# A change to a kernel

A Trainium2 kernel in raw Bass. Each change is traced through the code before it is run; then its result is given, and at the end why.

## The inputs

From the reference program:

~~~python
kernel_name = 'mk_macaron_d1_jaxref_r8_d6fcc6'
~~~

The reference program's inputs, by name, type and shape:

~~~text
L0_attn_x: float32 [32, 256, 128]
L0_attn_Wq: float32 [128, 128]
L0_attn_bq: float32 [128]
L0_attn_Wk: float32 [128, 128]
L0_attn_bk: float32 [128]
L0_attn_Wv: float32 [128, 128]
L0_attn_bv: float32 [128]
L0_attn_Wo: float32 [128, 128]
L0_attn_bo: float32 [128]
L0_attn_phase_modulators: float32 [16, 16]
L0_attn_interference_weights: float32 [16]
L0_ffn_cn_w1: float32 [128, 128]
L0_ffn_cn_b1: float32 [128]
L0_ffn_cn_w2: float32 [128, 64]
L0_ffn_cn_b2: float32 [64]
L0_ffn_cn_w3: float32 [64, 32]
L0_ffn_cn_b3: float32 [32]
L0_ffn_cn_w4: float32 [32, 1]
L0_ffn_cn_b4: float32 [1]
L0_ffn_gc_w1: float32 [128, 64]
L0_ffn_gc_b1: float32 [64]
L0_ffn_gc_w2: float32 [64, 32]
L0_ffn_gc_b2: float32 [32]
L0_ffn_gc_w3: float32 [32, 1]
L0_ffn_gc_b3: float32 [1]
L0_ffn_adaptive_range: float32 [1]
~~~

## The kernel

This version passes the check below. Parts that the changes do not touch are left out, as marked.

~~~python
from contextlib import ExitStack
import numpy as np
import concourse.bass as bass
from concourse import mybir
ALU = mybir.AluOpType
ACT = mybir.ActivationFunctionType
AX = mybir.AxisListType
F32 = mybir.dt.float32
I32 = mybir.dt.int32
P = 128
BATCH, SEQ = 32, 256
TOKENS = BATCH * SEQ
TILES = TOKENS // P
HEADS, HD, WL = 16, 8, 16
GROUPS, HPG = 4, 4
STRIP = 32
QUADS, BPQ = BATCH // 4, 4
QTOK = BPQ * SEQ
BANK = 512
SCALE = 1.0 / np.sqrt(HD)
KERR = 2.7e-18 * 1000000.0
LN_EPS = 1e-5
CYCLES = 3
EXACT_ONE_BOUND = 2.4e-4 / KERR
ROW_NORM2 = 129.0
_WIDTHS = [
# ... lines 27 to 32 left out
_EARLY_WIDTHS = [("wq", P), ("wk", P), ("bq", P), ("bk", P), ("iw", WL), ("pm", HEADS * WL)]
def _columns(widths):
    table, at = {}, 0
    for name, width in widths:
        table[name] = (at, width)
        at += width
    return table, at
COL, PARAM_COLS = _columns(_WIDTHS)
EARLY, EARLY_COLS = _columns(_EARLY_WIDTHS)
GQ, GK, GV, GBV, GKB, GQB = 0, P, 2 * P, 2 * P + STRIP, 2 * P + 2 * STRIP, 2 * P + 2 * STRIP + HPG
GCOLS = GQB + 1
def col(params, name, k=0, n=None):
    a, w = COL[name] if name in COL else EARLY[name]
    return params[:, a + k:a + k + (w if n is None else n)]
class Store:
    pass
def load_phase(nc, s, x_in, params_in, early_in, groups_in):
    with ExitStack() as ctx:
        def sem(name):
            return ctx.enter_context(nc.semaphore(name))
        params_loaded, early_loaded, groups_loaded = sem("params_loaded"), sem("early_loaded"), sem("groups_loaded")
        ones_set, squares_ready, sums_ready = sem("ones_set"), sem("squares_ready"), sem("sums_ready")
        angle_ready, sine_ready, step = sem("angle_ready"), sem("sine_ready"), sem("load_step")
        early = ctx.enter_context(nc.sbuf_tensor("early", [P, EARLY_COLS], F32))
        scratch = ctx.enter_context(nc.sbuf_tensor("guard_scratch", [P, 5 * P], F32))
        angle = ctx.enter_context(nc.sbuf_tensor("guard_angle", [P, 3, HEADS * WL], F32))
        turns = ctx.enter_context(nc.sbuf_tensor("guard_turns", [P, HEADS * WL], I32))
        tops = ctx.enter_context(nc.sbuf_tensor("guard_tops", [P, 4], F32))
        psum = ctx.enter_context(nc.psum_tensor("guard_psum", [P, BANK], F32))
        block = ctx.enter_context(nc.Block())
        x_tiles = x_in.rearrange("b (u p) f -> p (b u) f", p=P)
        @block.sync
        def _(sp):
            sp.dma_start(early[:], early_in).then_inc(early_loaded, 16)
            sp.dma_start(s.params[:], params_in).then_inc(params_loaded, 16)
            for c in range(s.x_chunks):
                n = TILES // s.x_chunks
                sp.dma_start(s.x[:, c * n:(c + 1) * n, :], x_tiles[:, c * n:(c + 1) * n, :]).then_inc(s.x_loaded[c], 16)
            sp.dma_start(s.groups[:], groups_in).then_inc(groups_loaded, 16)
            sp.wait_ge(groups_loaded, 16)
        @block.vector
        def _(dve):
            nc.vector.memset(scratch[:, 0:P], 1.0).then_inc(ones_set, 1)
            nc.vector.memset(s.eps[:], LN_EPS).then_inc(ones_set, 1)
            dve.wait_ge(early_loaded, 16)
            for k, name in enumerate(("wq", "wk", "bq", "bk")):
                ins = nc.vector.tensor_tensor(scratch[:, (k + 1) * P:(k + 2) * P], col(early, name),
                                              col(early, name), ALU.mult)
            ins.then_inc(squares_ready, 1)
            pm = col(early, "pm")
            nc.vector.tensor_scalar(angle[:, 0, :], pm, 1.0 / np.pi, 0.5, ALU.mult, ALU.add).then_inc(step, 1)
            dve.wait_ge(step, 1)
            nc.vector.tensor_copy(turns[:], angle[:, 0, :]).then_inc(step, 1)
            dve.wait_ge(step, 2)
            nc.vector.tensor_copy(angle[:, 1, :], turns[:]).then_inc(step, 1)
            dve.wait_ge(step, 3)
            hi = 3.140625
            nc.vector.scalar_tensor_tensor(out=angle[:, 0, :], in0=angle[:, 1, :], scalar=-hi, in1=pm,
                                           op0=ALU.mult, op1=ALU.add).then_inc(step, 1)
            dve.wait_ge(step, 4)
            nc.vector.scalar_tensor_tensor(out=angle[:, 2, :], in0=angle[:, 1, :], scalar=-(np.pi - hi),
                                           in1=angle[:, 0, :], op0=ALU.mult, op1=ALU.add).then_inc(step, 1)
            dve.wait_ge(step, 5)
            nc.vector.tensor_scalar(angle[:, 0, :], angle[:, 2, :], np.pi / 2, None, ALU.add).then_inc(angle_ready, 1)
            dve.wait_ge(sums_ready, 1)
            dve.wait_ge(squares_ready, 1)
            for k in range(2):
                nc.vector.tensor_scalar(scratch[:, (k + 1) * P:(k + 2) * P], psum[:, k * P:(k + 1) * P],
                                        2 * ROW_NORM2, None, ALU.mult).then_inc(step, 1)
            dve.wait_ge(step, 7)
            for k in range(2):
                nc.vector.scalar_tensor_tensor(out=scratch[:, (k + 3) * P:(k + 4) * P],
                                               in0=scratch[:, (k + 3) * P:(k + 4) * P], scalar=2.0,
                                               in1=scratch[:, (k + 1) * P:(k + 2) * P],
                                               op0=ALU.mult, op1=ALU.add).then_inc(step, 1)
            dve.wait_ge(step, 9)
            nc.vector.tensor_reduce(tops[:, 0:2], scratch[:, 3 * P:5 * P].rearrange("p (a b) -> p a b", a=2),
                                    AX.X, ALU.max).then_inc(step, 1)
            dve.wait_ge(step, 10)
            nc.vector.tensor_scalar(tops[:, 2:3], tops[:, 0:1], tops[:, 1:2], HD * HD * SCALE * SCALE,
                                    ALU.mult, ALU.mult).then_inc(step, 1)
            dve.wait_ge(step, 11)
            nc.vector.tensor_scalar(s.cos_is_one[:], tops[0:1, 2:3], EXACT_ONE_BOUND, None, ALU.is_le).then_inc(step, 1)
            dve.wait_ge(sine_ready, 1)
            nc.vector.scalar_tensor_tensor(out=s.chan_scale[:], in0=angle[:, 1, :], scalar=SCALE, in1=angle[:, 1, :],
                                           op0=ALU.mult, op1=ALU.mult).then_inc(step, 1)
            nc.vector.tensor_scalar(s.iw16[:], col(early, "iw"), 1.0 / WL, None, ALU.mult).then_inc(step, 1)
            dve.wait_ge(params_loaded, 16)
            ar = col(s.params, "arange")
            nc.vector.tensor_scalar(s.ffn_consts[:, 0:1], ar, 0.3, None, ALU.mult).then_inc(step, 1)
            nc.vector.tensor_scalar(s.ffn_consts[:, 1:2], ar, 0.7, None, ALU.mult).then_inc(step, 1)
            nc.vector.tensor_scalar(s.ffn_consts[:, 2:3], col(s.params, "b4"), 0.5, None, ALU.mult).then_inc(step, 1)
            nc.vector.tensor_scalar(s.ffn_consts[:, 3:4], col(s.params, "gb3"), 0.5, None, ALU.mult).then_inc(step, 1)
            dve.wait_ge(step, 18)
        @block.tensor
        def _(pe):
            pe.wait_ge(ones_set, 2)
            pe.wait_ge(squares_ready, 1)
            nc.tensor.matmul(psum[:, 0:2 * P], scratch[:, 0:P], scratch[:, P:3 * P], start=True,
                             stop=True).then_inc(sums_ready, 1)
        @block.scalar
        def _(act):
            act.wait_ge(angle_ready, 1)
            nc.scalar.activation(angle[:, 1, :], angle[:, 0, :], ACT.Sin).then_inc(sine_ready, 1)
            act.wait_ge(sine_ready, 1)
ST = 16
STEPS = CYCLES * TILES // ST
NORM_GROUPS = TILES // 8
class Norm:
    def __init__(self, nc, ctx, s, tag, psum, bank, keep=None):
        def sem(name):
            return ctx.enter_context(nc.semaphore(f"{name}_{tag}"))
        def sb(name, shape):
            return ctx.enter_context(nc.sbuf_tensor(f"{name}_{tag}", shape, F32))
        self.nc, self.s = nc, s
        self.stats_ready, self.moments_ready, self.std_ready = sem("stats_ready"), sem("moments_ready"), sem("std_ready")
        self.rstd_ready, self.scalars_ready = sem("rstd_ready"), sem("scalars_ready")
        self.normed_ready, self.turned_ready, self.ft_ready = sem("normed_ready"), sem("turned_ready"), sem("ft_ready")
        self.stats, self.moments = sb("ln_stats", [P, 8, 6]), sb("ln_moments", [P, TILES, 2])
        self.std, self.rstd = sb("ln_std", [P, TILES]), sb("ln_rstd", [P, TILES])
        self.shift = sb("ln_shift", [P, TILES])
        self.held = NORM_GROUPS if keep is not None else 2
        self.normed = keep if keep is not None else sb("ln_normed", [P, 16, P])
        self.psum, self.bank = psum, bank
    def moments_of(self, dve, g):
        nc = self.nc
        if g:
            dve.wait_ge(self.moments_ready, 8 * g)
        for k in range(8):
            nc.vector.bn_stats(self.stats[:, k, :], self.s.x[:, 8 * g + k, :]).then_inc(self.stats_ready, 1)
        for k in range(8):
            dve.wait_ge(self.stats_ready, 8 * g + k + 1)
            nc.vector.bn_aggr(self.moments[:, 8 * g + k, :], self.stats[:, k, :]).then_inc(self.moments_ready, 1)
    def root(self, act, g):
        act.wait_ge(self.moments_ready, 8 * g + 8)
        self.nc.scalar.activation(self.std[:, 8 * g:8 * g + 8], self.moments[:, 8 * g:8 * g + 8, 1], ACT.Sqrt,
                                  bias=self.s.eps[:]).then_inc(self.std_ready, 1)
    def scalars(self, dve, g):
        t = slice(8 * g, 8 * g + 8)
        dve.wait_ge(self.std_ready, g + 1)
        self.nc.vector.reciprocal(self.rstd[:, t], self.std[:, t]).then_inc(self.rstd_ready, 1)
        dve.wait_ge(self.rstd_ready, g + 1)
        self.nc.vector.scalar_tensor_tensor(out=self.shift[:, t], in0=self.moments[:, t, 0], scalar=-1.0,
                                            in1=self.rstd[:, t], op0=ALU.mult, op1=ALU.mult
                                            ).then_inc(self.scalars_ready, 1)
    def normalise(self, pool, g):
        pool.wait_ge(self.scalars_ready, g + 1)
        if g >= self.held:
            pool.wait_ge(self.turned_ready, g - 1)
        for k in range(8):
            t = 8 * g + k
            ins = self.nc.gpsimd.tensor_scalar(self.normed[:, 8 * (g % self.held) + k, :], self.s.x[:, t, :], self.rstd[:, t:t + 1],
                                               self.shift[:, t:t + 1], ALU.mult, ALU.add)
        ins.then_inc(self.normed_ready, 1)
    def turn(self, pe, g):
        pe.wait_ge(self.normed_ready, g + 1)
        if g >= 2:
            pe.wait_ge(self.ft_ready, g - 1)
        for k in range(8):
            b = self.bank + 2 * (g % 2) + k // 4
            ins = self.nc.tensor.transpose(self.psum[:, b, (k % 4) * P:(k % 4 + 1) * P], self.normed[:, 8 * (g % self.held) + k, :],
                                           col(self.s.params, "ident"))
        ins.then_inc(self.turned_ready, 1)
    def put(self, act, g, sums=None):
        act.wait_ge(self.turned_ready, g + 1)
        b = self.bank + 2 * (g % 2)
        n = 2 * BANK
        if sums is None:
            ins = self.nc.scalar.copy(self.s.ft[:, g * n:(g + 1) * n], self.psum[:, b:b + 2, :].rearrange("p a q -> p (a q)"))
        else:
            for k in range(4):
                q = slice((k % 2) * SEQ, (k % 2 + 1) * SEQ)
                ins = self.nc.scalar.activation(self.s.ft[:, g * n + k * SEQ:g * n + (k + 1) * SEQ],
                                                self.psum[:, b + k // 2, q], ACT.Identity,
                                                accum_out=sums[:, 4 * g + k:4 * g + k + 1])
        ins.then_inc(self.ft_ready, 1)
def norm_phase(nc, s, tag, normed, wait_load):
    with ExitStack() as ctx:
        psum = ctx.enter_context(nc.psum_tensor(f"ln_psum_{tag}", [P, 4, BANK], F32))
        norm = Norm(nc, ctx, s, tag, psum, 0, normed)
        block = ctx.enter_context(nc.Block())
        @block.vector
        def _(dve):
            for g in range(NORM_GROUPS + 1):
                if g < NORM_GROUPS:
                    if wait_load:
                        dve.wait_ge(s.x_loaded[g * s.x_chunks // NORM_GROUPS], 16)
                    norm.moments_of(dve, g)
                if g:
                    norm.scalars(dve, g - 1)
        @block.scalar
        def _(act):
            for g in range(NORM_GROUPS + 2):
                if g < NORM_GROUPS:
                    norm.root(act, g)
                if g >= 2:
                    norm.put(act, g - 2, s.row_sums)
            act.wait_ge(norm.ft_ready, NORM_GROUPS)
        @block.gpsimd
        def _(pool):
            for g in range(NORM_GROUPS):
                norm.normalise(pool, g)
        @block.tensor
        def _(pe):
            for g in range(NORM_GROUPS):
                norm.turn(pe, g)
def ffn_phase(nc, s, tag, normed, out):
    with ExitStack() as ctx:
        def sem(name):
            return ctx.enter_context(nc.semaphore(f"{name}_{tag}"))
        def sb(name, shape):
            return ctx.enter_context(nc.sbuf_tensor(f"{name}_{tag}", shape, F32))
# ... lines 245 to 247 left out
        coef_ready, prod_ready, rows_ready, rows_kept = (sem("coef_ready"), sem("prod_ready"), sem("rows_ready"),
                                                         sem("rows_kept"))
        turned_ready, ft_ready, half_added, x_ready, stored = (sem("turned_ready"), sem("ft_ready"), sem("half_added"),
                                                               sem("x_ready"), sem("stored"))
        g1, g2, gt, base = (sb("gc_h1", [P, BATCH]), sb("gc_h2", [P, BATCH]), sb("gc_tanh", [P, BATCH]),
                            sb("gc_base", [P, BATCH]))
        h1, h2, h3 = sb("h1", [P, 4, BANK]), sb("h2", [P, 2, BANK]), sb("h3", [P, BANK])
        th, coef = sb("th", [P, 4 * ST]), sb("coef", [P, ST])
        prod, fresh, halves = sb("prod", [P, ST, P]), sb("fresh", [P, ST, P]), sb("halves", [P, ST, P])
        halved = sem("halved")
        psum = ctx.enter_context(nc.psum_tensor(f"ffn_psum_{tag}", [P, 8, BANK], F32))
        L1, L2, L3, L4, TURN = 0, 2, 4, 5, 6
        norm = Norm(nc, ctx, s, tag + "_next", psum, 2) if out is None else None
        block = ctx.enter_context(nc.Block())
        p = s.params
        def chunk_cols(t, c, n=1):
            return bass.ds((t % 4) * (4 * BANK) + c * BANK, n * BANK)
        def iterations(eng, body, context_layer=None):
            for t in range(4):
                body(t, 0, t, False)
                if context_layer is not None and t < 3:
                    context_layer(t)
            for t in range(4, 7):
                body(t, 0, 3, True)
            with eng.Fori(7, STEPS) as t:
                body(t, 0, 3, True)
            for t in range(STEPS, STEPS + 3):
                body(t, t - STEPS + 1, 3, False)
        @block.tensor
        def _(pe):
            def context_layer(k):
                if k:
                    pe.wait_ge(g_act, k)
                w, rows, hidden = (("gw1", P, s.row_sums), ("gw2", 64, g1), ("gw3", STRIP, g2))[k]
                nc.tensor.matmul(psum[0:(64, STRIP, P)[k], TURN + k % 2, 0:BATCH], col(p, w)[0:rows, :],
                                 hidden[0:rows, :], start=True, stop=True).then_inc(g_mm, 1)
            def turn(t, half):
                if half == 0:
                    pe.wait_ge(rows_ready, t - 3)
                if not isinstance(t, int) or t > 4 or half:
                    pe.wait_ge(ft_ready, (t - 4) * 2 + half)
                for k in range(8):
                    ins = nc.tensor.transpose(psum[:, TURN + k // 4, (k % 4) * P:(k % 4 + 1) * P],
                                              fresh[:, half * 8 + k, :], col(p, "ident"))
                ins.then_inc(turned_ready, 1)
            def body(t, lo, hi, turns):
                if turns:
                    turn(t, 0)
                if hi >= 3:
                    u = t - 3
                    pe.wait_ge(h3_ready, u + 1)
                    if not (isinstance(t, int) and t == 3):
                        pe.wait_ge(tanh_ready, u)
                    for r in range(4):
                        ins = nc.tensor.matmul(psum[:, L4, 0:ST].rearrange("p (c r) -> p c r", r=4)[:, :, r],
                                               h3[:, r * P:(r + 1) * P], col(p, "w4"), start=(r == 0), stop=(r == 3),
                                               skip_group_check=True)
                    ins.then_inc(l4_ready, 1)
                if lo <= 2 <= hi:
                    pe.wait_ge(h2_ready, t - 1)
                    for c in range(4):
                        ins = nc.tensor.matmul(psum[STRIP * c:STRIP * (c + 1), L3, :],
                                               col(p, "w3", (c % 2) * STRIP, STRIP), h2[:, c // 2, :], start=True, stop=True)
                    ins.then_inc(l3_ready, 1)
                if turns:
                    turn(t, 1)
                if lo <= 1 <= hi:
                    pe.wait_ge(h1_ready, t * 2)
                    for c in range(4):
                        ins = nc.tensor.matmul(psum[64 * (c % 2):64 * (c % 2) + 64, L2 + c // 2, :], col(p, "w2"),
                                               h1[:, c, :], start=True, stop=True)
                    ins.then_inc(l2_ready, 1)
                if lo <= 0:
                    for c in range(4):
                        if turns and c % 2 == 0:
                            pe.wait_ge(ft_ready, (t - 4) * 2 + c // 2 + 1)
                        if c >= 2:
                            pe.wait_ge(h1_ready, t * 2 + 1)
                        ins = nc.tensor.matmul(psum[:, L1 + c % 2, :], col(p, "w1"), s.ft[:, chunk_cols(t, c)],
                                               start=True, stop=True)
                        if c % 2:
                            ins.then_inc(l1_ready, 1)
            iterations(pe, body, context_layer)
            if norm:
                for g in range(NORM_GROUPS):
                    norm.turn(pe, g)
        @block.scalar
        def _(act):
            def context_layer(k):
                act.wait_ge(g_mm, k + 1)
                dst, rows, func, bias, scale = (
                    (g1, 64, ACT.Gelu, col(p, "gb1"), 1.0 / SEQ),
                    (g2, STRIP, ACT.Gelu, col(p, "gb2"), 1.0),
                    (gt, P, ACT.Tanh, s.ffn_consts[:, 3:4], 0.5))[k]
                nc.scalar.activation(dst[0:rows, :], psum[0:rows, TURN + k % 2, 0:BATCH], func, bias=bias[0:rows, :],
                                     scale=scale).then_inc(g_act, 1)
            def put(t, half):
                act.wait_ge(turned_ready, (t - 4) * 2 + half + 1)
                nc.scalar.copy(s.ft[:, chunk_cols(t, 2 * half, 2)],
                               psum[:, TURN:TURN + 2, :].rearrange("p a q -> p (a q)")).then_inc(ft_ready, 1)
            def body(t, lo, hi, turns):
                if turns:
                    put(t, 0)
                if hi >= 3:
                    u = t - 3
                    act.wait_ge(l4_ready, u + 1)
                    if not isinstance(t, int) or u >= 4:
                        act.wait_ge(coef_ready, u - 3)
                    nc.scalar.activation(th[:, bass.ds((u % 4) * ST, ST)], psum[:, L4, 0:ST], ACT.Tanh, bias=s.ffn_consts[:, 2:3],
                                         scale=0.5).then_inc(tanh_ready, 1)
                if lo <= 2 <= hi:
                    act.wait_ge(l3_ready, t - 1)
                    nc.scalar.activation(h3[:], psum[:, L3, :], ACT.Gelu, bias=col(p, "b3")).then_inc(h3_ready, 1)
                if turns:
                    put(t, 1)
                if lo <= 1 <= hi:
                    act.wait_ge(l2_ready, t)
                    nc.scalar.activation(h2[:], psum[:, L2:L2 + 2, :], ACT.Gelu, bias=col(p, "b2")).then_inc(h2_ready, 1)
                if lo <= 0:
                    for k in range(2):
                        act.wait_ge(l1_ready, t * 2 + k + 1)
                        nc.scalar.activation(h1[:, 2 * k:2 * k + 2, :], psum[:, L1:L1 + 2, :], ACT.Gelu,
                                             bias=col(p, "b1")).then_inc(h1_ready, 1)
            iterations(act, body, context_layer)
            if norm:
                for g in range(NORM_GROUPS + 2):
                    if g < NORM_GROUPS:
                        norm.root(act, g)
                    if g >= 2:
                        norm.put(act, g - 2)
                act.wait_ge(norm.ft_ready, NORM_GROUPS)
        @block.gpsimd
        def _(pool):
            def keep(u):
                nc.gpsimd.tensor_copy(normed[:, bass.ds((u % 4) * ST, ST), :], fresh[:]).then_inc(rows_kept, 1)
            with pool.Fori(0, STEPS - 8) as u:
                pool.wait_ge(rows_ready, u + 1)
                keep(u)
            for k in range(4):
                pool.wait_ge(rows_ready, STEPS - 8 + k + 1)
                if k:
                    pool.wait_ge(half_added, k)
                nc.gpsimd.tensor_scalar(halves[:], fresh[:], 0.5, 1.0, ALU.mult, ALU.mult).then_inc(halved, 1)
                keep(STEPS - 8 + k)
                pool.wait_ge(halved, k + 1)
                xs = s.x[:, k * ST:(k + 1) * ST, :]
                nc.gpsimd.tensor_tensor(xs, xs, halves[:], ALU.add).then_inc(half_added, 1)
            if norm:
                for g in range(NORM_GROUPS):
                    norm.normalise(pool, g)
        @block.vector
        def _(dve):
            dve.wait_ge(g_act, 3)
            nc.vector.tensor_scalar(base[:], gt[:], s.ffn_consts[:, 1:2], 0.1, ALU.mult, ALU.add).then_inc(base_ready, 1)
            dve.wait_ge(base_ready, 1)
            def product(u, first):
                dve.wait_ge(tanh_ready, u + 1)
                if not first:
                    dve.wait_ge(prod_ready, u)
                batches = base[:, bass.ds((u % 4) * (ST // 2), ST // 2)].rearrange("p (b o) -> p b o", o=1)
                nc.vector.scalar_tensor_tensor(out=coef[:].rearrange("p (b o) -> p b o", o=2),
                                               in0=th[:, bass.ds((u % 4) * ST, ST)].rearrange("p (b o) -> p b o", o=2),
                                               scalar=s.ffn_consts[:, 0:1],
                                               in1=batches.to_broadcast([P, ST // 2, 2]),
                                               op0=ALU.mult, op1=ALU.add).then_inc(coef_ready, 1)
                dve.wait_ge(coef_ready, u + 1)
                nc.vector.tensor_tensor(prod[:], normed[:, bass.ds((u % 4) * ST, ST), :],
                                        coef[:].rearrange("p (t o) -> p t o", o=1).to_broadcast([P, ST, P]),
                                        ALU.mult).then_inc(prod_ready, 1)
                dve.wait_ge(prod_ready, u + 1)
            TWIST = ((0, 2, ALU.add), (1, 3, ALU.subtract), (2, 0, ALU.subtract), (3, 1, ALU.add))
            def cycle(u, first):
                product(u, first)
                if not first:
                    dve.wait_ge(rows_kept, u)
                    dve.wait_ge(turned_ready, u * 2)
                for dst, src, op in TWIST:
                    ins = nc.vector.tensor_tensor(fresh[:, :, dst * STRIP:(dst + 1) * STRIP],
                                                  normed[:, bass.ds((u % 4) * ST, ST), dst * STRIP:(dst + 1) * STRIP],
                                                  prod[:, :, src * STRIP:(src + 1) * STRIP], op)
                ins.then_inc(rows_ready, 1)
            cycle(0, True)
            with dve.Fori(1, STEPS - 4) as u:
                cycle(u, False)
            def last_cycle(u, k):
                if k == 0:
                    dve.wait_ge(rows_kept, STEPS - 4)
                xs = s.x[:, k * ST:(k + 1) * ST, :]
                product(u, False)
                dve.wait_ge(half_added, k + 1)
                for dst, src, op in TWIST:
                    part = xs[:, :, dst * STRIP:(dst + 1) * STRIP]
                    ins = nc.vector.scalar_tensor_tensor(out=part, in0=prod[:, :, src * STRIP:(src + 1) * STRIP],
                                                         scalar=(0.5 if op == ALU.add else -0.5), in1=part,
                                                         op0=ALU.mult, op1=ALU.add)
                ins.then_inc(x_ready, 1)
            for k in range(4):
                last_cycle(STEPS - 4 + k, k)
                if norm:
                    dve.wait_ge(x_ready, k + 1)
                    for g in (2 * k, 2 * k + 1):
                        norm.moments_of(dve, g)
                        if g:
                            norm.scalars(dve, g - 1)
            if norm:
                norm.scalars(dve, NORM_GROUPS - 1)
        @block.sync
        def _(sp):
            if out is None:
                sp.wait_ge(x_ready, 4)
            else:
                out_tiles = out.rearrange("b (u p) f -> p (b u) f", p=P)
                for k in range(4):
                    sp.wait_ge(x_ready, k + 1)
                    sp.dma_start(out_tiles[:, k * ST:(k + 1) * ST, :], s.x[:, k * ST:(k + 1) * ST, :]).then_inc(stored, 16)
                sp.wait_ge(stored, 16 * 4)
N_CELLS = HPG * WL // 2
BODIES = QUADS * GROUPS
# ... lines 466 to 484 left out
PROLOGUE = ([("k", 0), ("k", 1), ("q", 0), ("q", 1), ("v", 0), ("v", 1)] +
            [("nat", (n // 4, n % 4)) for n in range(16)] + [("peak", 0), ("peak", 1)] +
            [("st", (j, b)) for j in range(3) for b in range(4)])
UNITS_FIRST = sum(len(c) for c in cells(True, False))
UNITS = sum(len(c) for c in cells(False, False))
assert len(PROLOGUE) % 4 == 0 and UNITS_FIRST % 4 == 0 and UNITS % 4 == 0
V_AT = [u for c in cells(False, False) for u in c].index(("v", 1)) + 1
V_AT_FIRST = [u for c in cells(True, False) for u in c].index(("v", 1)) + 1
def units_before(i):
    if isinstance(i, int) and i == 0:
        return len(PROLOGUE)
    return (i - 1) * UNITS + (len(PROLOGUE) + UNITS_FIRST)
def attention_phase(nc, s):
    with ExitStack() as ctx:
        def sem(name):
            return ctx.enter_context(nc.semaphore(name))
        def sb(name, shape):
            return ctx.enter_context(nc.sbuf_tensor(name, shape, F32))
        staged = sem("staged")
        work_ready, work_used = sem("work_ready"), sem("work_used")
# ... lines 505 to 510 left out
        rows = sb("rows", [P, QTOK])
        gp = sb("gp", [P, GCOLS])
# ... lines 513 to 525 left out
        psum = ctx.enter_context(nc.psum_tensor("att_psum", [P, 8, BANK], F32))
        PV = 4
        block = ctx.enter_context(nc.Block())
        p = s.params
        gv = v_next[:].rearrange("p b k j s -> p (b k) j s")
        def body_loop(eng, body):
            body(0, True, False)
            with eng.Fori(1, BODIES - 1) as i:
                body(i, False, False)
            body(BODIES - 1, False, True)
        def taken(eng):
            return eng.If(eng.value_load(s.cos_is_one[0:1, 0:1], min_val=0, max_val=1) == 1)
        @block.gpsimd
        def _(pool):
            with taken(pool):
                def stage(i, used):
                    if used is not None:
                        pool.wait_ge(work_used, used)
                    nc.gpsimd.tensor_copy(gp[:], s.groups[:, bass.ds((i % GROUPS) * GCOLS, GCOLS)]).then_inc(staged, 1)
                    nc.gpsimd.tensor_copy(rows[:], s.ft[:, bass.ds((i // GROUPS) * QTOK, QTOK)]).then_inc(staged, 1)
                stage(0, None)
                stage(1, PROLOGUE.index(("v", 1)) + 1)
                nc.gpsimd.tensor_tensor(s.x[:], s.x[:], col(p, "bo").rearrange("p (o f) -> p o f", o=1)
                                        .to_broadcast([P, TILES, P]), ALU.add).then_inc(bias_added, 1)
                stage(2, units_before(0) + V_AT_FIRST)
                with pool.Fori(3, BODIES) as i:
                    stage(i, units_before(i - 2) + V_AT)
        @block.scalar
        def _(act):
            with taken(act):
                scale = act.alloc_register("channel_scale")
                def head(i, j):
                    act.wait_ge(work_used, units_before(i) + (4 if j == HPG - 1 else 4 * (j + 1) - 12))
                    for w in range(WL):
                        m = i * N_CELLS + j * (WL // 2) + w // 2
                        if w % 2 == 0 and not (isinstance(i, int) and i == 0 and j == 0 and w < 4):
                            act.wait_ge(pv_ready, m - 1)
                        act.reg_load(scale, s.chan_scale[0:1, bass.ds((i % GROUPS) * (HPG * WL) + j * WL + w, 1)]
                                     .bitcast(I32))
                        nc.scalar.activation(ex[:, w % 4].rearrange("p b k q -> p (b k q)"),
                                             st[:, j].rearrange("p b q -> p (b q)"), ACT.Exp,
                                             scale=scale).then_inc(exp_done, 1)
                def body(i, first, last):
                    for j in range(HPG):
                        head(i, j)
                body_loop(act, body)
        @block.tensor
        def _(pe):
            with taken(pe):
                def short(kind, k, n, slot, body_i):
                    if not isinstance(n, int) or n >= 4:
                        pe.wait_ge(work_used, n - 3)
                    bank = psum[:, slot, :]
                    if kind == "k" and k == 0:
                        pe.wait_ge(staged, (body_i + 1) * 2 + 2)
                    if kind in ("k", "q"):
                        w = gp[:, GK:GK + P] if kind == "k" else gp[:, GQ:GQ + P]
# ... lines 583 to 587 left out
                    elif kind == "nat":
                        b, j = k
                        if j == 0 and b == 0:
                            pe.wait_ge(work_used, n - 2)
                        for qc in range(2):
                            ins = nc.tensor.matmul(bank[:, qc * SEQ:(qc + 1) * SEQ], qs[:, b, qc * P:(qc + 1) * P],
                                                   km[:, j, b, :], start=(qc == 0), stop=(qc == 1), skip_group_check=True)
                    elif kind == "peak":
                        pe.wait_ge(work_used, n - k)
                        for t in range(4):
                            ins = nc.tensor.transpose(bank[:, t * P:(t + 1) * P], peak[:, 2 * k + t // 2, t % 2, :],
                                                      col(p, "ident"))
                    elif kind == "st":
                        j, b = k
                        if (j, b) == (0, 0):
                            pe.wait_ge(work_used, n)
                        for kc in range(2):
                            ins = nc.tensor.matmul(bank[:, kc * SEQ:(kc + 1) * SEQ], km[:, j, b, kc * P:(kc + 1) * P],
# ... lines 606 to 611 left out
                    elif kind == "wo":
                        if k == 0:
                            pe.wait_ge(work_used, n)
                            pe.wait_ge(wo_staged, body_i)
                        for t in range(4):
# ... lines 617 to 636 left out
                def body(i, first, last):
                    n0, u = units_before(i), 0
                    for c, plan in enumerate(cells(first, last)):
                        for kind, k in plan:
                            short(kind, k, n0 + u, u % 4, i)
                            u += 1
                        pv(i, c)
                body_loop(pe, body)
                n0 = units_before(BODIES - 1) + 8
                for u, (kind, k) in enumerate([("turn", 0), ("turn", 1), ("wo", 0), ("wo", 1)]):
                    short(kind, k, n0 + u, u % 4, BODIES)
        @block.vector
        def _(dve):
            with taken(dve):
                nc.vector.memset(v_next[:], 0.0).then_inc(zeros_set, 1)
                nc.vector.memset(peak[:], 0.0).then_inc(zeros_set, 1)
                dve.wait_ge(zeros_set, 2)
                nc.vector.memset(v_next[:, :, :, :, HD:HD + 1], 1.0).then_inc(zeros_set, 1)
                dve.wait_ge(zeros_set, 3)
                def evacuate(kind, k, n, slot, i):
                    dve.wait_ge(work_ready, n + 1)
# ... lines 658 to 675 left out
                    elif kind == "peak":
                        dve.wait_ge(work_used, n - 18 - k)
                        two = qs[:, 2 * k:2 * k + 2, :]
                        ins = nc.vector.tensor_tensor(two, two, bank.rearrange("p (b q) -> p b q", b=2), ALU.add)
# ... lines 680 to 691 left out
                    elif kind == "wo":
                        tile0 = ((i - 1) // GROUPS) * (2 * BPQ) + 4 * k
                        cols = s.x[:, bass.ds(tile0, 4), :]
                        dve.wait_ge(bias_added, 1)
                        dve.wait_ge(work_used, n - 8)
                        ins = nc.vector.tensor_tensor(cols, cols, bank.rearrange("p (t f) -> p t f", t=4), ALU.add)
                    ins.then_inc(work_used, 1)
                def post(i, j):
                    n = (i * HPG + j) * 4
# ... lines 701 to 709 left out
                    dve.wait_ge(post_step, n + 3)
                    nc.vector.tensor_reduce(att[:, :, j * HD:(j + 1) * HD], weighed[:], AX.X, ALU.add).then_inc(post_step, 1)
                for n, (kind, k) in enumerate(PROLOGUE):
                    evacuate(kind, k, n, n % 4, -1)
                def body(i, first, last):
                    n0, u = units_before(i), 0
                    if first:
                        dve.wait_ge(work_used, PROLOGUE.index(("v", 1)) + 1)
                        nc.vector.tensor_copy(v_now[:], v_next[:]).then_inc(v_ready, 1)
                    for c, plan in enumerate(cells(first, last)):
# ... lines 720 to 727 left out
                        if c == N_CELLS - 1 and not last:
                            dve.wait_ge(work_used, n0 + u - 30)
                            nc.vector.tensor_copy(v_now[:], v_next[:]).then_inc(v_ready, 1)
                        if pair == 0 and not (first and c == 0):
# ... lines 732 to 739 left out
                def stage_wo(i):
                    nc.vector.tensor_copy(wo_now[:], p[0:STRIP, bass.ds(COL["wo"][0] + ((i - 1) % GROUPS) * P, P)]
                                          ).then_inc(wo_staged, 1)
# ... lines 743 to 748 left out
def attention_general_phase(nc, s):
    with ExitStack() as ctx:
        def sem(name):
            return ctx.enter_context(nc.semaphore(name))
        def sb(name, shape, dt=F32):
            return ctx.enter_context(nc.sbuf_tensor(name, shape, dt))
# ... lines 755 to 760 left out
        rows, gp = sb("g_rows", [P, SEQ]), sb("g_params", [P, GCOLS])
# ... lines 762 to 770 left out
        psum = ctx.enter_context(nc.psum_tensor("g_psum", [P, 8, BANK], F32))
        KQ, V, QK, PT, OUT, AT, RES = 0, 1, 2, 3, 4, 5, 7
        block = ctx.enter_context(nc.Block())
        p = s.params
        def loops(eng, head, channel, head_end, batch_end):
            flag = eng.value_load(s.cos_is_one[0:1, 0:1], min_val=0, max_val=1)
            with eng.If(flag == 0):
                with eng.Fori(0, BATCH) as b:
                    with eng.Fori(0, HEADS) as h:
                        n = b * HEADS + h
                        head(b, h, n)
                        with eng.Fori(0, WL) as w:
                            channel(h, w, b * (HEADS * WL) + h * WL + w)
                        head_end(b, h, n)
                    batch_end(b)
        def nothing(*_):
            pass
        @block.vector
        def _(dve):
            def done():
                nc.vector.drain()
# ... lines 792 to 808 left out
            def channel(h, w, r):
# ... lines 810 to 840 left out
                for a in range(2):
                    nc.vector.scalar_tensor_tensor(out=mix[:, a, :], in0=e[:, a, :], scalar=gain[:, 1, a:a + 1],
                                                   in1=mix[:, a, :], op0=ALU.mult, op1=ALU.add).then_inc(g_mixed, 1)
                done()
            def head_end(b, h, n):
                dve.wait_ge(g_turned, n + 1)
                nc.vector.tensor_copy(probs[:], psum[:, PT, :].rearrange("p (a q) -> p a q", a=2)).then_inc(g_probs, 1)
                dve.wait_ge(g_heads_out, n + 1)
                nc.vector.tensor_copy(att[:, :, bass.ds(h * HD, HD)],
                                      psum[:, OUT, 0:2 * HD].rearrange("p (a d) -> p a d", a=2)).then_inc(g_head_in, 1)
            def batch_end(b):
                dve.wait_ge(g_att_turned, b + 1)
                for a in range(2):
                    nc.vector.tensor_copy(att_t[:, a], psum[0:STRIP, AT + a, :].rearrange("p (g q) -> p g q", g=GROUPS)
                                          ).then_inc(g_att_in, 1)
                cols = s.x[:, bass.ds(b * 2, 2), :]
                nc.vector.tensor_tensor(cols, cols, col(p, "bo").rearrange("p (o f) -> p o f", o=1)
                                        .to_broadcast([P, 2, P]), ALU.add)
                done()
                dve.wait_ge(g_result, b + 1)
                nc.vector.tensor_tensor(cols, cols, psum[:, RES, 0:2 * P].rearrange("p (a f) -> p a f", a=2),
                                        ALU.add).then_inc(g_added, 1)
            loops(dve, head, channel, head_end, batch_end)
        @block.scalar
        def _(act):
            def channel(h, w, r):
                act.wait_ge(g_angles, r + 1)
                nc.scalar.activation(sine[:], angle[:], ACT.Sin).then_inc(g_sines, 1)
                act.wait_ge(g_shifted, r + 1)
                for a in range(2):
                    nc.scalar.activation(e[:, a, :], x[:, a, :], ACT.Exp, bias=negmax[:, a:a + 1],
                                         accum_out=total[:, a:a + 1]).then_inc(g_exps, 1)
            loops(act, nothing, channel, nothing, nothing)
        @block.tensor
        def _(pe):
            def head(b, h, n):
                pe.wait_ge(g_staged, n * 2 + 2)
                nc.tensor.matmul(psum[:, KQ, 0:SEQ], gp[:, GK:GK + P], rows[:], start=True, stop=False,
                                 skip_group_check=True)
                nc.tensor.matmul(psum[:, KQ, SEQ:2 * SEQ], gp[:, GQ:GQ + P], rows[:], start=False, stop=True,
                                 skip_group_check=True)
                for k in range(2):
                    ins = nc.tensor.matmul(psum[:, V, k * STRIP:(k + 1) * STRIP], rows[:, k * P:(k + 1) * P],
                                           gp[:, GV:GV + STRIP], start=(k == 0), stop=(k == 1), skip_group_check=True)
                ins.then_inc(g_projected, 1)
                pe.wait_ge(g_operands, n * 3 + 3)
                for a in range(2):
                    ins = nc.tensor.matmul(psum[:, QK, a * SEQ:(a + 1) * SEQ], qs[:, a * P:(a + 1) * P], km[:],
                                           start=(a == 0), stop=(a == 1), skip_group_check=True)
                ins.then_inc(g_scores, 1)
            def head_end(b, h, n):
                pe.wait_ge(g_mixed, n * (2 * WL) + 2 * WL)
                for a in range(2):
                    for k in range(2):
                        ins = nc.tensor.transpose(psum[:, PT, k * SEQ + a * P:k * SEQ + (a + 1) * P],
                                                  mix[:, a, k * P:(k + 1) * P], col(p, "ident"))
                ins.then_inc(g_turned, 1)
                pe.wait_ge(g_probs, n + 1)
                for a in range(2):
                    for k in range(2):
                        ins = nc.tensor.matmul(psum[:, OUT, a * HD:(a + 1) * HD], probs[:, k, a * P:(a + 1) * P],
                                               v[:, k, :], start=(a == 0 and k == 0), stop=(k == 1), skip_group_check=True)
                ins.then_inc(g_heads_out, 1)
            def batch_end(b):
                pe.wait_ge(g_head_in, b * HEADS + HEADS)
                for a in range(2):
                    for g in range(GROUPS):
                        ins = nc.tensor.transpose(psum[0:STRIP, AT + a, g * P:(g + 1) * P],
                                                  att[:, a, g * STRIP:(g + 1) * STRIP], col(p, "ident"))
                ins.then_inc(g_att_turned, 1)
                pe.wait_ge(g_att_in, b * 2 + 2)
                for a in range(2):
                    for g in range(GROUPS):
                        ins = nc.tensor.matmul(psum[:, RES, a * P:(a + 1) * P], att_t[:, a, g, :],
                                               col(p, "wo", g * P, P)[0:STRIP, :], start=(a == 0 and g == 0),
                                               stop=(g == GROUPS - 1), skip_group_check=True)
                ins.then_inc(g_result, 1)
                pe.wait_ge(g_added, b + 1)
            loops(pe, head, nothing, head_end, batch_end)
def build(nc, x_in, params_in, early_in, groups_in, out):
    with ExitStack() as ctx:
        def sb(name, shape, dt=F32):
            return ctx.enter_context(nc.sbuf_tensor(name, shape, dt))
        s = Store()
        s.x_chunks = 8
        s.x_loaded = [ctx.enter_context(nc.semaphore(f"x_loaded_{c}")) for c in range(s.x_chunks)]
        s.params = sb("params", [P, PARAM_COLS])
        s.groups = sb("groups", [P, GROUPS * GCOLS])
        s.x = sb("x", [P, TILES, P])
        s.ft = sb("ft", [P, TOKENS])
        s.chan_scale = sb("chan_scale", [P, HEADS * WL])
        s.iw16 = sb("iw16", [P, WL])
        s.ffn_consts = sb("ffn_consts", [P, 4])
# ... lines 934 to 937 left out
        with nc.sbuf_tensor("normed_a", [P, TILES, P], F32) as normed:
# ... lines 939 to 942 left out
        with nc.sbuf_tensor("normed_c", [P, TILES, P], F32) as normed:
            norm_phase(nc, s, "c", normed, False)
            ffn_phase(nc, s, "c", normed, out)
def strip_columns(w):
    w = np.asarray(w)
    out = np.zeros(w.shape[:-1] + (GROUPS, HPG, STRIP), w.dtype)
    out[..., 1:1 + HD] = w.reshape(w.shape[:-1] + (GROUPS, HPG, HD))
    return out.reshape(w.shape[:-1] + (GROUPS, P))
def lay_out(d):
    f = np.float32
    par, early = np.zeros((P, PARAM_COLS), f), np.zeros((P, EARLY_COLS), f)
    def put(name, value, rows=P):
        array, a = (par, COL[name][0]) if name in COL else (early, EARLY[name][0])
        array[:rows, a:a + value.shape[-1]] = value
# ... lines 957 to 997 left out
def kernel(**inputs):
# ... lines 999 to 1006 left out
    for name, a in (("x", np.ascontiguousarray(d["x"])), ("params", par), ("early", early), ("groups", grp)):
        arrays[f"in_{name}_dram"] = a
        args.append(nc.dram_tensor(f"in_{name}_dram", a.shape, mybir.dt.from_np(a.dtype), kind="ExternalInput").ap())
    args.append(nc.dram_tensor("out_dram", (BATCH, SEQ, P), F32, kind="ExternalOutput").ap())
# ... lines 1011 to 1014 left out
~~~

## The check

Each version is built for the chip and then run in the instruction-level simulator with its race detector on. The run must end, and the outputs must be finite and agree with the reference within bounds. A version can fail by a data race, a semaphore race, a deadlock, NaN or inf, wrong values, a read of memory that it has not written, or a refusal by the build. The simulator fills memory that was never written with NaN and refuses most reads of bytes that still belong to an earlier tile.

## Change 1, to the kernel above

~~~diff
--- before.py
+++ after.py
@@ -50,7 +50,7 @@
     with ExitStack() as ctx:
         def sem(name):
             return ctx.enter_context(nc.semaphore(name))
-        params_loaded, early_loaded, groups_loaded = sem("params_loaded"), sem("early_loaded"), sem("groups_loaded")
+        params_loaded, early_loaded = sem("params_loaded"), sem("early_loaded")
         ones_set, squares_ready, sums_ready = sem("ones_set"), sem("squares_ready"), sem("sums_ready")
         angle_ready, sine_ready, step = sem("angle_ready"), sem("sine_ready"), sem("load_step")
         early = ctx.enter_context(nc.sbuf_tensor("early", [P, EARLY_COLS], F32))
@@ -64,12 +64,12 @@
         @block.sync
         def _(sp):
             sp.dma_start(early[:], early_in).then_inc(early_loaded, 16)
-            sp.dma_start(s.params[:], params_in).then_inc(params_loaded, 16)
             for c in range(s.x_chunks):
                 n = TILES // s.x_chunks
+                if c == 1:
+                    sp.dma_start(s.params[:], params_in).then_inc(params_loaded, 16)
                 sp.dma_start(s.x[:, c * n:(c + 1) * n, :], x_tiles[:, c * n:(c + 1) * n, :]).then_inc(s.x_loaded[c], 16)
-            sp.dma_start(s.groups[:], groups_in).then_inc(groups_loaded, 16)
-            sp.wait_ge(groups_loaded, 16)
+            sp.dma_start(s.groups[:], groups_in).then_inc(s.groups_loaded, 16)
         @block.vector
         def _(dve):
             nc.vector.memset(scratch[:, 0:P], 1.0).then_inc(ones_set, 1)
@@ -175,17 +175,19 @@
         self.nc.vector.scalar_tensor_tensor(out=self.shift[:, t], in0=self.moments[:, t, 0], scalar=-1.0,
                                             in1=self.rstd[:, t], op0=ALU.mult, op1=ALU.mult
                                             ).then_inc(self.scalars_ready, 1)
-    def normalise(self, pool, g):
-        pool.wait_ge(self.scalars_ready, g + 1)
+        self.normalise(dve, self.nc.vector, g, range(self.POOL_TILES, 8))
+    POOL_TILES = 3
+    def normalise(self, eng, ops, g, tiles):
+        eng.wait_ge(self.scalars_ready, g + 1)
         if g >= self.held:
-            pool.wait_ge(self.turned_ready, g - 1)
-        for k in range(8):
+            eng.wait_ge(self.turned_ready, g - 1)
+        for k in tiles:
             t = 8 * g + k
-            ins = self.nc.gpsimd.tensor_scalar(self.normed[:, 8 * (g % self.held) + k, :], self.s.x[:, t, :], self.rstd[:, t:t + 1],
-                                               self.shift[:, t:t + 1], ALU.mult, ALU.add)
+            ins = ops.tensor_scalar(self.normed[:, 8 * (g % self.held) + k, :], self.s.x[:, t, :], self.rstd[:, t:t + 1],
+                                    self.shift[:, t:t + 1], ALU.mult, ALU.add)
         ins.then_inc(self.normed_ready, 1)
     def turn(self, pe, g):
-        pe.wait_ge(self.normed_ready, g + 1)
+        pe.wait_ge(self.normed_ready, 2 * g + 2)
         if g >= 2:
             pe.wait_ge(self.ft_ready, g - 1)
         for k in range(8):
@@ -231,7 +233,7 @@
         @block.gpsimd
         def _(pool):
             for g in range(NORM_GROUPS):
-                norm.normalise(pool, g)
+                norm.normalise(pool, nc.gpsimd, g, range(norm.POOL_TILES))
         @block.tensor
         def _(pe):
             for g in range(NORM_GROUPS):
@@ -253,8 +255,7 @@
                             sb("gc_base", [P, BATCH]))
         h1, h2, h3 = sb("h1", [P, 4, BANK]), sb("h2", [P, 2, BANK]), sb("h3", [P, BANK])
         th, coef = sb("th", [P, 4 * ST]), sb("coef", [P, ST])
-        prod, fresh, halves = sb("prod", [P, ST, P]), sb("fresh", [P, ST, P]), sb("halves", [P, ST, P])
-        halved = sem("halved")
+        prod, fresh = sb("prod", [P, ST, P]), sb("fresh", [P, ST, P])
         psum = ctx.enter_context(nc.psum_tensor(f"ffn_psum_{tag}", [P, 8, BANK], F32))
         L1, L2, L3, L4, TURN = 0, 2, 4, 5, 6
         norm = Norm(nc, ctx, s, tag + "_next", psum, 2) if out is None else None
@@ -378,23 +379,12 @@
                 act.wait_ge(norm.ft_ready, NORM_GROUPS)
         @block.gpsimd
         def _(pool):
-            def keep(u):
+            with pool.Fori(0, STEPS - 4) as u:
+                pool.wait_ge(rows_ready, u + 1)
                 nc.gpsimd.tensor_copy(normed[:, bass.ds((u % 4) * ST, ST), :], fresh[:]).then_inc(rows_kept, 1)
-            with pool.Fori(0, STEPS - 8) as u:
-                pool.wait_ge(rows_ready, u + 1)
-                keep(u)
-            for k in range(4):
-                pool.wait_ge(rows_ready, STEPS - 8 + k + 1)
-                if k:
-                    pool.wait_ge(half_added, k)
-                nc.gpsimd.tensor_scalar(halves[:], fresh[:], 0.5, 1.0, ALU.mult, ALU.mult).then_inc(halved, 1)
-                keep(STEPS - 8 + k)
-                pool.wait_ge(halved, k + 1)
-                xs = s.x[:, k * ST:(k + 1) * ST, :]
-                nc.gpsimd.tensor_tensor(xs, xs, halves[:], ALU.add).then_inc(half_added, 1)
             if norm:
                 for g in range(NORM_GROUPS):
-                    norm.normalise(pool, g)
+                    norm.normalise(pool, nc.gpsimd, g, range(norm.POOL_TILES))
         @block.vector
         def _(dve):
             dve.wait_ge(g_act, 3)
@@ -427,8 +417,14 @@
                                                   prod[:, :, src * STRIP:(src + 1) * STRIP], op)
                 ins.then_inc(rows_ready, 1)
             cycle(0, True)
-            with dve.Fori(1, STEPS - 4) as u:
+            with dve.Fori(1, STEPS - 8) as u:
                 cycle(u, False)
+            with dve.Fori(STEPS - 8, STEPS - 4) as u:
+                cycle(u, False)
+                dve.wait_ge(rows_ready, u + 1)
+                xs = s.x[:, bass.ds((u % 4) * ST, ST), :]
+                nc.vector.scalar_tensor_tensor(out=xs, in0=fresh[:], scalar=0.5, in1=xs,
+                                               op0=ALU.mult, op1=ALU.add).then_inc(half_added, 1)
             def last_cycle(u, k):
                 if k == 0:
                     dve.wait_ge(rows_kept, STEPS - 4)
@@ -454,6 +450,7 @@
         @block.sync
         def _(sp):
             if out is None:
+                sp.wait_ge(s.groups_loaded, 16)
                 sp.wait_ge(x_ready, 4)
             else:
                 out_tiles = out.rearrange("b (u p) f -> p (b u) f", p=P)
@@ -539,11 +536,9 @@
         def _(pool):
             with taken(pool):
                 def stage(i, used):
-                    if used is not None:
-                        pool.wait_ge(work_used, used)
+                    pool.wait_ge(work_used, used)
                     nc.gpsimd.tensor_copy(gp[:], s.groups[:, bass.ds((i % GROUPS) * GCOLS, GCOLS)]).then_inc(staged, 1)
                     nc.gpsimd.tensor_copy(rows[:], s.ft[:, bass.ds((i // GROUPS) * QTOK, QTOK)]).then_inc(staged, 1)
-                stage(0, None)
                 stage(1, PROLOGUE.index(("v", 1)) + 1)
                 nc.gpsimd.tensor_tensor(s.x[:], s.x[:], col(p, "bo").rearrange("p (o f) -> p o f", o=1)
                                         .to_broadcast([P, TILES, P]), ALU.add).then_inc(bias_added, 1)
@@ -648,6 +643,8 @@
         @block.vector
         def _(dve):
             with taken(dve):
+                nc.vector.tensor_copy(gp[:], s.groups[:, 0:GCOLS]).then_inc(staged, 1)
+                nc.vector.tensor_copy(rows[:], s.ft[:, 0:QTOK]).then_inc(staged, 1)
                 nc.vector.memset(v_next[:], 0.0).then_inc(zeros_set, 1)
                 nc.vector.memset(peak[:], 0.0).then_inc(zeros_set, 1)
                 dve.wait_ge(zeros_set, 2)
@@ -924,6 +921,7 @@
         s = Store()
         s.x_chunks = 8
         s.x_loaded = [ctx.enter_context(nc.semaphore(f"x_loaded_{c}")) for c in range(s.x_chunks)]
+        s.groups_loaded = ctx.enter_context(nc.semaphore("groups_loaded"))
         s.params = sb("params", [P, PARAM_COLS])
         s.groups = sb("groups", [P, GROUPS * GCOLS])
         s.x = sb("x", [P, TILES, P])
~~~

### Trace

1. The hunks in order.
 - `load_phase`: local `groups_loaded` becomes `s.groups_loaded`. The params DMA moves behind x chunk 0. The wait on groups is removed.
 - `Norm`: `scalars` ends with a DVE `normalise` over tiles 3..7. `normalise` takes an engine and a tile range. `turn` waits `normed_ready` for 2g+2.
 - `norm_phase` and `ffn_phase` Pool: tiles 0..2 only.
 - `ffn_phase`: `halves` and `halved` go. The Pool loop is one `Fori(0, STEPS - 4)`. DVE gains a `Fori(STEPS - 8, STEPS - 4)` that adds 0.5 of `fresh` into `s.x` and increments `half_added`.
 - SP in `ffn_phase`: waits `s.groups_loaded` when `out is None`.
 - `attention_phase`: stage 0 (`gp`, `rows`, `staged`) moves from Pool to DVE.
 - `build`: the new semaphore.

2. Load order. Does anything read params, x or groups early? DVE still has `dve.wait_ge(params_loaded, 16)` before `arange`, so params have landed before the load block ends. Each x chunk keeps its own semaphore, waited for before `moments_of`. The 8 chunks match 8 norm groups. `groups` is read by attention staging, and SP waits for its full 16 in the ffn phase called without `out`. The calls between the norms (939 to 942) are left out, but phase c has `out`, so the earlier ffn with `norm` is the `out is None` one. The block holding that wait precedes attention.

3. Half additions. STEPS = 3*64/16 = 12. `cycle(0)`, then u = 1..3, then u = 4..7 with the add; (u % 4)*16 gives tiles 0, 16, 32, 48, all 64 once. The old Pool code used k = 0..3 for u = 4..7, the same tiles. `fresh` is complete by `dve.wait_ge(rows_ready, u + 1)`. `half_added` reaches 4, and `last_cycle` waits k+1.

4. Is `fresh` overwritten while the new add reads it? The next `cycle` first runs `product(u+1)`, issued behind the add on DVE, whose queue the Trainium skill's PSUM page calls strict FIFO. It waits `coef_ready` and `prod_ready` for instructions later than the add. Only then come the TWIST writes, also behind `rows_kept` and `turned_ready`. Pool's copies of u = 0..7 give `rows_kept` 8, as `last_cycle` wants with STEPS-4 = 8. That suspicion is closed.

5. Attention stage 0. DVE copies `s.groups[:, 0:GCOLS]` and `s.ft[:, 0:QTOK]`, the i = 0 slices. `staged` goes to 2 and PE's first short waits (-1+1)*2+2 = 2. Could Pool's increments 3 and 4 mix in? Pool's `stage(1, ...)` first waits `work_used` for 6; DVE produces those only after `work_ready`, which follows PE work behind the `staged` wait. The two producers are strictly ordered, and the WAW on `gp` and `rows` is ordered too. Both copies are SBUF to SBUF fp32, legal on DVE.

6. Operands of the DVE normalise. `rstd` and `shift` are [P,1] fp32 scalars. `eng.wait_ge(self.scalars_ready, g + 1)` comes after the shift write, and `rstd_ready` was waited earlier. Tiles 3..7 and 0..2 cover the eight slots disjointly.

7. Can the DVE wait `turned_ready` for g-1 deadlock? In `norm_phase`, held = 8, so it is never taken. In ffn, held = 2. For g = 2 it needs `turned_ready` 1, so `turn(0)`. PE reaches that after its iterations, whose last Act dependency is `coef_ready` 11-3 = 8, reached at u = 7 before `last_cycle`. Pool has finished its keeps with `rows_ready` 8. For g = 4, `turned_ready` 3 needs `turn(2)`, needing `ft_ready` 1 from `put(0)`, issued after `root(2)`, which needs only moments of group 2. For g = 7, `turned_ready` 6 needs `turn(5)` and `ft_ready` 4, `put(3)` after `root(5)`; those moments are already out. No cycle.

8. Now `normed_ready`. Two engines increment it: DVE once per group (count d) and Pool once per group (count p). PE tests `d + p >= 2g + 2`. Must the sum imply d >= g+1 and p >= g+1?
 - Pool ahead: Pool's group g+1 waits `scalars_ready` g+2, raised by DVE behind its own normalise(g). So p <= d+1, and a sum of 2g+2 forces d >= g+1. That side holds.
 - DVE ahead: what holds DVE behind Pool? `scalars(g+1)` waits `std_ready` g+2, and `normalise` waits `scalars_ready`, its own. Neither names Pool.

9. First trip in `norm_phase`, g = 0, wait for 2. DVE runs `moments_of(0)`, `moments_of(1)`, `scalars(0)` with normalise(0): d = 1. Then `moments_of(2)`, `scalars(1)`, which needs `std_ready` 2. Act issues `root(0)`, `root(1)`, and `root(2)` before `put(0)`, so none of those needs PE. normalise(1) takes d to 2. With Pool still in tiles 0..2 of group 0, p = 0 and the sum 2 releases `turn(0)`, which reads Pool's slots 0..2. Even d = 3 is reachable before `turn(0)`.

10. Middle trip g = 4, wait for 10. d = 6 needs `root(5)`, behind `put(2)` in Act's order, so `turned_ready` 3; that is PE past group 2 only. Pool may have p = 4: sum 10 with Pool's group 4 unfinished. Last trip g = 7, wait 16: totals are 8 + 8, so only this one is exact. In ffn with held = 2, DVE's normalise(g+1) needs `turned_ready` g, satisfied before `turn(g)`, so d = g+2, p = g is again admitted.

11. Does timing close it? Pool has 3 tiles against DVE's 5 plus 8 `bn_stats` and 8 `bn_aggr` before its next increment, so Pool probably lands first and values come out right. That is duration, not a semaphore order. The wait for 2g+2 can be met by the increments {DVE g+1, Pool g+1} or by DVE's next one in place of Pool's, unordered with the wait.

12. Weighing. Loads, half additions, stage 0 and deadlock close. The remaining fault is the shared `normed_ready`: different increments can meet PE's wait, first at `turn(0)` of the first norm phase. The consequence on an unlucky schedule would be a stale transpose, but the ambiguous wait itself is met first, so the forecast is a semaphore race; a pass remains possible if the detector follows only the observed order.

Verdict before the run: it fails with a semaphore race (chance of passing: 23 in 100).

### Result

The version failed with a semaphore race.

~~~text
SemaphoreRace: DVE (I-229) increments semaphore 122:normed_ready_a from 2 to 3 and is not ordered after PE (I-516)'s wait for it >= 2, which can be met by Pool (I-484) (incremented it to 2) and also by this update: on hardware the wait may pass after either.
~~~

## Trying a fix

Steps 8 and 9 found it: `normed_ready_a` sums two producers. PE (I-516) waits for 2 at `turn(0)`; Pool (I-484) supplied the second count, and DVE (I-229), raising it to 3, could stand in. Each engine needs its own semaphore and wait.

~~~diff
--- before.py
+++ after.py
@@ -149,4 +149,5 @@
         self.rstd_ready, self.scalars_ready = sem("rstd_ready"), sem("scalars_ready")
         self.normed_ready, self.turned_ready, self.ft_ready = sem("normed_ready"), sem("turned_ready"), sem("ft_ready")
+        self.dve_normed_ready = sem("dve_normed_ready")
         self.stats, self.moments = sb("ln_stats", [P, 8, 6]), sb("ln_moments", [P, TILES, 2])
         self.std, self.rstd = sb("ln_std", [P, TILES]), sb("ln_rstd", [P, TILES])
@@ -186,7 +187,8 @@
             ins = ops.tensor_scalar(self.normed[:, 8 * (g % self.held) + k, :], self.s.x[:, t, :], self.rstd[:, t:t + 1],
                                     self.shift[:, t:t + 1], ALU.mult, ALU.add)
-        ins.then_inc(self.normed_ready, 1)
+        ins.then_inc(self.normed_ready if tiles.start == 0 else self.dve_normed_ready, 1)
     def turn(self, pe, g):
-        pe.wait_ge(self.normed_ready, 2 * g + 2)
+        pe.wait_ge(self.normed_ready, g + 1)
+        pe.wait_ge(self.dve_normed_ready, g + 1)
         if g >= 2:
             pe.wait_ge(self.ft_ready, g - 1)
~~~

Each semaphore now has one producer that increments once per group, so g + 1 on both means that tiles 0 to 2 and 3 to 7 of group g are written. `Norm` is shared, so the ffn use is mended too. One more semaphore per `Norm` should fit, and no new wait cycle appears. What remains is a fault hidden behind this one, in the moved half additions, the groups load or stage 0. Chance of passing: 86 in 100.

The patched version passed the check.

The run confirms that one count per producer ends the race in the simulator; the patched version was not run on a chip. The patch cures the fault: `turn` now names both engines' shares. It gives up no overlap and no part of the change, and costs one semaphore per `Norm` and one more PE wait per `turn`. `staged` also has two producers, but step 5 shows them ordered, so it needs no mending.

## Why change 1 failed

The message applies this rule: an increment that a wait for at least a count did not count is safe when it is ordered after the wait, or after the increments that the wait counted. The code shows that DVE's next increment is ordered after neither PE's wait nor Pool's increment, since with `held` at 8 neither Pool nor PE holds DVE back there. The kernel before the change had one producer, Pool, so each value of `normed_ready` named its finished groups.

By the code a chip could be harmed: `turn(0)` could transpose slots that Pool has not written. Pool has the smaller share, but no wait makes it finish first. This was not run on a chip.

The trace in hindsight. The forecast was right. Step 8 decided it by asking what each engine's count implies, step 9 named two DVE increments as a way to reach the count, and step 11 set that beside the intended pair, one from each engine. The message's sequence, Pool before the later DVE increment, agrees with step 11's guess about the order of arrival; the guess rested on durations, not on a count. The patched version keeps the load order, half additions, stage 0 and DVE normalise, so those closures of steps 2 to 7 are supported in the simulator. Step 5 leaned on left-out prologue and `evacuate` lines, and step 2 on the left-out calls between the norms.

To carry over. When a change splits one producer's work over two engines that increment the same semaphore, check for each wait whether one engine can run ahead and supply the other's share of the count. An ordering in one direction, here Pool behind DVE, does not order the other.
